# A change to a kernel

A Trainium2 kernel in raw Bass. Each change is traced through the code before it is run; then its result is given, and at the end why.

## The inputs

From the reference program:

~~~python
kernel_name = 'mk_xattn_ffn_d2_seqx_r4_43a457'
~~~

The reference program's inputs, by name, type and shape:

~~~text
x: float32 [16, 256, 256]
ctx_1024: float32 [16, 256, 256]
L0_xattn_igate_w: float32 [8, 768]
L0_xattn_igate_b: float32 [8]
L0_xattn_fgate_w: float32 [8, 768]
L0_xattn_fgate_b: float32 [8]
L0_xattn_ln_scale: float32 [256]
L0_ffn_gate_w: float32 [16, 256]
L0_ffn_Wg: float32 [16, 512, 256]
L0_ffn_Wu: float32 [16, 512, 256]
L0_ffn_Wd: float32 [16, 256, 512]
L0_ffn_Ws_g: float32 [512, 256]
L0_ffn_Ws_u: float32 [512, 256]
L0_ffn_Ws_d: float32 [256, 512]
L1_ffn_Wg: float32 [256, 8]
L1_ffn_bg: float32 [8]
L1_ffn_W1: float32 [8, 256, 1024]
L1_ffn_b1: float32 [8, 1024]
L1_ffn_W2: float32 [8, 1024, 256]
L1_ffn_b2: float32 [8, 256]
L1_ffn_gamma: float32 [256]
L1_ffn_beta: float32 [256]
~~~

## The kernel

This version passes the check below. Parts that the changes do not touch are left out, as marked.

~~~python
import numpy as np
import concourse.bass as bass
from concourse import mybir
from contextlib import ExitStack
FP = mybir.dt.float32
BF = mybir.dt.bfloat16
U32 = mybir.dt.uint32
I32 = mybir.dt.int32
FR = mybir.dt.float32r
ALU = mybir.AluOpType
ACT = mybir.ActivationFunctionType
AX = mybir.AxisListType
B, S, D, NH = 16, 256, 256, 8
# ... lines 14 to 23 left out
class Sig:
    def __init__(self, sem):
        self.sem, self.n, self.end, self.at = sem, 0, 0, {}
    def up(self, *key, by=1):
        self.n += by
        self.at[key] = self.n
        return self.sem, by
    def of(self, *key):
        if not self.end:
            return self.sem, 1
        return self.sem, self.at[key]
    def all(self):
        return self.sem, self.end or 1
class Bank:
    def __init__(self, t):
        self.t, self.until = t, None
    def take(self, sig, *key):
        was, self.until = self.until, (sig, key)
        return was[0].of(*was[1]) if was else None
class Turns:
    def __init__(self, banks):
        self.banks, self.i, self.got = banks, -1, {}
    def take(self, use, sig, *key):
        self.i = (self.i + 1) % len(self.banks)
        bank = self.banks[self.i]
        self.got[use] = bank.t
        return bank.t, bank.take(sig, *key)
    def of(self, *use):
        return self.got.get(use, self.banks[0].t)
# ... lines 53 to 59 left out
def build(nc, A, out):
    ctx = ExitStack()
    with ctx:
# ... lines 63 to 78 left out
        quad = ctx.enter_context(nc.psum_tensor("quad", [128, 4, 512], FP))
        banks = [Bank(quad[:, i, :]) for i in range(4)]
        banks += [Bank(ctx.enter_context(nc.psum_tensor(f"pb{i}", [128, 512], FP))) for i in range(4, 8)]
# ... lines 82 to 85 left out
        class Mem:
            def __init__(self):
                self.st = ExitStack()
            def sb(self, name, shape, dt=FP):
                return self.st.enter_context(nc.sbuf_tensor(name, shape, dt))
# ... lines 91 to 108 left out
        const_g = sig("const_pool")
        stage_done = sig("stage_done")
        M1 = Mem()
        gw0 = M1.sb("gw0", [128, 2, 6, 8])
        gw = M1.sb("gw", [128, 2, 4, 32])
        gb = M1.sb("gb", [128, 2])
        lns = M1.sb("lns", [128, D])
        rw = M1.sb("rw", [128, 2, E0])
        rth = M1.sb("rth", [128, 2, E0], FR)
        rtl = M1.sb("rtl", [128, 2, E0], FR)
        wsh = M1.sb("wsh", [128, 3, 1024], FR)
        wsl = M1.sb("wsl", [128, 3, 1024], FR)
# ... lines 121 to 124 left out
        cb = M1.ring("cb", 2, [128, 2, D])
        cT = M1.ring("cT", 8, [128, 2, S])
        qT = M1.ring("qT", 8, [128, 2, S])
        qsm = M1.ring("qsm", 2, [128, 2, 16])
        tsm = M1.ring("tsm", 2, [128, 2, 2, 16])
        Hh = M1.ring("hTh", 2, [128, 2, 512], FR)
        Hl = M1.ring("hTl", 2, [128, 2, 512], FR)
        x1 = M1.ring("x1", 6, [128, 2, D])
        MB = M1.ring("MB", 2, [128, NH, S])
        Dm = M1.ring("Dm", 2, [128, 2, NH, 128])
        V = M1.ring("V1", 2, [128, 2, NH, 33])
        wV = M1.ring("wV", 2, [128, NH, 33])
        KV = M1.ring("KV", 2, [128, 2, 4, 33])
# ... lines 138 to 147 left out
        gf = M1.sb("gf", [128, 512])
# ... lines 149 to 157 left out
        small_ld, ws_ld, rw_ld = sig("small_loaded"), sig("shared_w_loaded"), sig("router_w_loaded")
# ... lines 159 to 166 left out
        pe_prep, pe_att = sig("pe_prep"), sig("pe_attend")
        pe_tail, pe_ffn = sig("pe_tail"), sig("pe_shared")
        v_w, a_w = sig("dve_weights"), sig("act_weights")
        v_prep, v_att, v_tail = sig("dve_prep"), sig("dve_attend"), sig("dve_tail")
        v_ffn, v_rt = sig("dve_shared"), sig("dve_route")
        a_prep, a_att, a_tail = sig("act_prep"), sig("act_attend"), sig("act_tail")
# ... lines 173 to 191 stand in the diff
            pe.wait_ge(*const_g.of("stri"))
            def q_transposed(b):
                bank, was = misc.take(("q", b), a_prep, "qT", b)
# ... lines 195 to 202 left out
            def gates(g):
                bank, was = misc.take(("gate", g), v_prep, "rows", g)
# ... lines 205 to 219 left out
            def gate_cols(g):
# ... lines 221 to 229 left out
            def scores(b):
                if b:
                    pe.wait_ge(*a_att.of("O", b - 1))
                    pe.wait_ge(*v_att.of("Oa", b - 1))
                pe.wait_ge(*a_prep.of("qT", b))
                for c in range(2):
                    for k in range(2):
                        s0 = 256 * c + 128 * k
                        for r in range(4):
                            hs = slice(32 * r, 32 * r + 32)
# ... lines 240 to 270 stand in the diff
                if was:
                    pe.wait_ge(*was)
                pe.wait_ge(*v_tail.of(b, "Ht"))
# ... lines 274 to 278 left out
            def router(b):
                bank, was = misc.take(("lg", b), a_tail, "lg", b)
                if was:
                    pe.wait_ge(*was)
                if b == 0:
                    pe.wait_ge(*v_w.of("router"))
                pe.wait_ge(*v_tail.of(b, "Hl"))
                p = b // 2 % 2
                for c in range(2):
                    ts = slice(256 * (b % 2) + 128 * c, 256 * (b % 2) + 128 * c + 128)
                    n = 0
                    for a_, b_ in ((Hh, rth), (Hl, rth), (Hh, rtl)):
                        for k in range(2):
# ... lines 292 to 312 stand in the diff
                    pe.wait_ge(*was)
                if tt == 0:
                    pe.wait_ge(*g_ffn.of("hl", p, 3))
                n = 0
                for f in range(4):
                    for a_, b_ in ((hhs, wsh), (hhs, wsl), (hls, wsh)):
# ... lines 319 to 321 left out
                ins.then_inc(*pe_ffn.up("dn", p, tt))
            def scores_transposed(r):
                bank, was = misc.take(("sc", r), a_rt, "sc", r)
# ... lines 325 to 330 left out
            def picks_transposed(r):
                bank, was = misc.take(("ix", r), v_rt, "idx", r)
                if was:
                    pe.wait_ge(*was)
# ... lines 335 to 388 stand in the diff
            v.memset(epsc[:, :], R32 * 1e-6).then_inc(*v_w.up("eps"))
            def norm_x(b):
                s = qsm[b % 2]
# ... lines 392 to 401 left out
            def norm_q(b):
# ... lines 403 to 407 left out
            def forget_1(g):
# ... lines 409 to 413 left out
                v.scalar_tensor_tensor(out=r_e[:, :], in0=r_z[:, :], scalar=-1.0, in1=r_z[:, :],
                                       op0=ALU.mult, op1=ALU.min).then_inc(*v_prep.up("e", g))
            def forget_2(g):
                v.wait_ge(*a_prep.of("ln", g))
                v.scalar_tensor_tensor(out=r_z[:, :], in0=r_z[:, :], scalar=0.0, in1=r_l[:, :],
                                       op0=ALU.min, op1=ALU.subtract).then_inc(*v_prep.up("z", g))
                v.wait_ge(*v_prep.of("z", g))
                v.tensor_tensor_scan(r_cs[:, :], ones[:, 0:256], r_z[:, :], 0.0, ALU.mult, ALU.add).then_inc(*v_prep.up("cs", g))
                v.wait_ge(*v_prep.of("cs", g))
                v.tensor_tensor(r_a[:, :], r_ig[:, :], r_cs[:, :], ALU.subtract).then_inc(*v_prep.up("a", g))
                v.wait_ge(*v_prep.of("a", g))
                v.tensor_tensor_scan(r_M[:, :], r_a[:, :], r_a[:, :], -3.0e38, ALU.max, ALU.max).then_inc(*v_prep.up("M", g))
# ... lines 426 to 447 stand in the diff
                v.tensor_tensor(o, o, quad[:, 1, 0:264].rearrange("p (h d) -> p h d", h=8), ALU.add).then_inc(*v_att.up("Oa", b))
            def tail_heads(b):
                o, n_, s = Oo[b % 2], nn[b % 2], tsm[b % 2]
                v.wait_ge(*a_att.of("O", b))
                v.wait_ge(*v_att.of("Oa", b))
                v.scalar_tensor_tensor(out=n_[:, 0, :, :], in0=o[:, :, :, 32], scalar=-1.0, in1=o[:, :, :, 32],
                                       op0=ALU.mult, op1=ALU.max).then_inc(*v_tail.up(b, "abs"))
                v.wait_ge(*v_tail.of(b, "abs"))
                v.scalar_tensor_tensor(out=n_[:, 1, :, :], in0=n_[:, 0, :, :], scalar=R32 * 1e-6, in1=cols[b // 4 % 2][:, 2:4, heads(b)],
                                       op0=ALU.add, op1=ALU.max).then_inc(*v_tail.up(b, "max"))
                v.wait_ge(*v_tail.of(b, "max"))
                v.reciprocal(n_[:, 0, :, :], n_[:, 1, :, :]).then_inc(*v_tail.up(b, "rec"))
                v.wait_ge(*v_tail.of(b, "rec"))
# ... lines 461 to 479 left out
            def tail_residual(b):
# ... lines 481 to 496 left out
            def tail_norm(b):
# ... lines 498 to 505 left out
            def split_h(b):
                v.wait_ge(*a_tail.of("Hh", b))
                ts = slice(256 * (b % 2), 256 * (b % 2) + 256)
                v.tensor_tensor(Hl[b // 2 % 2][:, :, ts], misc.of("H", b)[:, :].rearrange("p (k t) -> p k t", k=2),
                                Hh[b // 2 % 2][:, :, ts], ALU.subtract).then_inc(*v_tail.up(b, "Hl"))
            def gate_up(p, f):
# ... lines 512 to 515 left out
                v.tensor_tensor(gf[:, :], gs[f % 2][:, :], banks[5].t[:, :], ALU.mult).then_inc(*v_ffn.up("gf", p, f))
            def add_down(p, tt):
# ... lines 518 to 522 left out
            def route_max(r):
# ... lines 524 to 528 left out
            def route_prob(r):
# ... lines 530 to 536 left out
            def route_pick(r, rounds=range(4)):
# ... lines 538 to 546 left out
            def route_rounds(r, rounds):
                for rd in rounds:
# ... lines 549 to 557 left out
                    else:
                        v.tensor_scalar(ixf[:, :], ix[:, :], bof[:, 0:1], None, ALU.add).then_inc(*v_rt.up("ixf", r))
            def route_lists(r):
                v.wait_ge(*pe_tail.of("ix", r))
                bank = misc.of("ix", r)
                for bl in range(8):
                    jj, bg = bl % 4, 2 * r + bl // 4
                    ps = slice(32 * jj, 32 * jj + 32)
# ... lines 566 to 650 stand in the diff
            def q_copy(b):
                a.wait_ge(*pe_prep.of("q", b))
                if b >= 8:
                    a.wait_ge(*pe_att.of("qKV", b - 8))
                a.copy(qT[b % 8][:, :, :], misc.of("q", b)[:, :].rearrange("p (k t) -> p k t", k=2)).then_inc(*a_prep.up("qT", b))
            def forget_log(g):
                a.wait_ge(*v_prep.of("e", g))
                a.activation(r_l[:, :], r_e[:, :], ACT.Exp).then_inc(*a_prep.up("exp", g))
                a.wait_ge(*a_prep.of("exp", g))
                a.activation(r_l[:, :], r_l[:, :], ACT.Ln, bias=ones[:, 0:1]).then_inc(*a_prep.up("ln", g))
            def forget_exp(g):
                a.wait_ge(*v_prep.of("t", g))
                a.activation(r_ee[:, :], r_t[:, :], ACT.Exp, scale=-1.0)
                a.activation(r_wf[:, 0:128], r_a[:, 0:128], ACT.Exp, bias=r_nM[:, 127:128])
                a.activation(r_wf[:, 128:256], r_nM[:, 128:256], ACT.Exp, bias=r_M[:, 127:128]).then_inc(*a_prep.up("wf", g))
            def cols_copy(g):
# ... lines 667 to 678 left out
            def v_copy(b):
# ... lines 680 to 685 left out
            def decay(b, c):
# ... lines 687 to 699 left out
            def o_copy(b):
                a.wait_ge(*pe_att.of("CV", b, 0))
                if b >= 2:
                    a.wait_ge(*v_tail.of(b - 2, "h"))
                a.copy(Oo[b % 2][:, 0, :, :], quad[:, 0, 0:264].rearrange("p (h d) -> p h d", h=8)).then_inc(*a_att.up("O", b))
            def h_copy(b):
# ... lines 706 to 711 left out
            def logits(b):
                a.wait_ge(*pe_tail.of("lg", b))
                a.copy(lgt[b // 8][:, :, b % 8, :], misc.of("lg", b)[:, 0:2 * E0].rearrange("p (c e) -> p c e", c=2)
                       ).then_inc(*a_tail.up("lg", b))
            def gelu(p, f):
                a.wait_ge(*pe_ffn.of("up", p, f, 0))
                if p or f >= 2:
                    a.wait_ge(*v_ffn.of("gf", *((p, f - 2) if f >= 2 else (p - 1, f + 2))))
                a.activation(gs[f % 2][:, :], banks[4].t[:, :], ACT.Gelu).then_inc(*a_ffn.up("gelu", p, f))
            def h_round(p, f):
                a.wait_ge(*v_ffn.of("gf", p, f))
                if f == 0 and p:
                    a.wait_ge(*pe_ffn.of("dn", p - 1, 3))
                a.copy(hhs[:, f, :], gf[:, :]).then_inc(*a_ffn.up("hh", p, f))
            def route_exp(r):
                l3 = lgt[r][:, :, :, :].rearrange("p c b e -> p (c b) e")
                a.wait_ge(*v_rt.of("sub", r))
                a.activation(l3, l3, ACT.Exp).then_inc(*a_rt.up("exp", r))
            def route_scores(r):
                a.wait_ge(*pe_tail.of("sc", r))
# ... lines 732 to 796 stand in the diff
            g.memset(gw[:, :, :, :], 0.0).then_inc(*const_g.up("gb0"))
            g.memset(ones[:, :], 1.0)
            g.memset(mhalf[:, :], -0.5).then_inc(*const_g.up("ones"))
            g.iota(pint[:, 0:1], [[0, 1]], base=0, channel_multiplier=1).then_inc(*const_g.up("pint"))
            for b in range(2):
                ins = g.memset(V[b][:, :, :, 32:33], 1.0)
            ins.then_inc(*const_g.up("V1"))
            g.wait_ge(*const_g.of("ones"))
            g.affine_select(out=ident[:, :], in_=ident[:, :], compare_op=ALU.not_equal, fill=1.0,
                            base=0, pattern=[[-1, 128]], channel_multiplier=1).then_inc(*const_g.up("id"))
            g.affine_select(out=hm4[:, :], in_=ones[:, 0:4], compare_op=ALU.is_ge, fill=0.0,
                            base=0, pattern=[[-32, 4]], channel_multiplier=1).then_inc(*const_g.up("hm0"))
# ... lines 809 to 820 left out
            def norm_x(b):
                g.wait_ge(*v_prep.of("ag", b))
                rsqrt(qsm[b % 2][:, :, :], g_prep, "r", b)
            def weigh_v(b):
# ... lines 825 to 828 left out
                g.tensor_tensor(wV[b % 2][:, :, :], V[b % 2][:, 0, :, :],
                                cols[b // 4 % 2][:, 4, heads(b)].unsqueeze(2).to_broadcast([128, 8, 33]), ALU.mult).then_inc(*g_att.up("wV", b))
            def causal(b, c):
# ... lines 832 to 834 left out
                g.affine_select(out=m, in_=m, compare_op=ALU.is_ge, fill=-1e30, base=0,
                                pattern=[[0, NH], [1, 128]], channel_multiplier=-1).then_inc(*g_att.up("M", b, c))
            def tail_h(b):
                g.wait_ge(*v_tail.of(b, "ha"))
                rsqrt(tsm[b % 2][:, 0, :, :], g_tail, "h", b)
            def tail_x(b):
                g.wait_ge(*v_tail.of(b, "xa"))
                rsqrt(tsm[b % 2][:, 1, :, :], g_tail, "x", b)
# ... lines 843 to 877 stand in the diff
                    sp.wait_ge(*pe_prep.of("q", b - 4))
                sp.dma_start(xp[b % 4][:, :, :], by_chunk(A["x"][rows(b), :])).then_inc(*xp_ld[b % 4].up(b, by=16))
            def ctxT_in(b):
                if b >= 8:
                    sp.wait_ge(*pe_att.of("S", b - 8))
                sp.dma_start(cT[b % 8][:, :, :], A["ctxT"][:, rows(b)].rearrange("(k p) t -> p k t", p=128)
                             ).then_inc(*cT_ld[b % 8].up(b, by=16))
            def ctx_in(b):
                if b >= 2:
                    sp.wait_ge(*pe_att.of("KV", b - 2))
                sp.dma_start(cb[b % 2][:, :, :], by_chunk(A["ctx"][rows(b), :])).then_inc(*cb_ld[b % 2].up(b, by=16))
            def residual_in(b):
                if b >= 2:
                    sp.wait_ge(*v_tail.of(b - 2, "x1"))
                sp.dma_start(xr[b % 2][:, :, :], by_chunk(A["x"][rows(b), :])).then_inc(*xr_ld[b % 2].up(b, by=16))
# ... lines 893 to 896 left out
            def max_in(b):
# ... lines 898 to 901 left out
                sp.dma_start(MB[b % 2][:, :, :].rearrange("p h t -> p (h t)"),
                             to_all(dM[b].rearrange("h t -> (h t)"), NH * S)).then_inc(*MB_ld[b % 2].up(b, by=16))
            def h_out(b):
                sp.wait_ge(*v_tail.of(b, "Ht"))
                sp.dma_start(by_chunk(dH[rows(b), :]), Ht[b % 2][:, :, :]).then_inc(*H_st[b % 2].up(b, by=16))
            for b in range(4):
                x_in(b)
            for t, w in enumerate((A["igate_w"], A["fgate_w"])):
                sp.dma_start(gw0[:, t, :, :], w.rearrange("k p h -> p k h")).then_inc(*small_ld.up("w", t, by=16))
            for b in range(2):
                ctxT_in(b)
            sp.wait_ge(*const_g.of("gb0"))
            for t, w in enumerate((A["igate_b"], A["fgate_b"])):
                for j in range(4):
# ... lines 916 to 954 stand in the diff
        M3 = Mem()
        W1 = M3.sb("W1", [128, E1, 2, H1])
# ... lines 957 to 976 left out
        def pe_stage2(pe):
# ... lines 978 to 1001 left out
            def down(x, tt):
# ... lines 1003 to 1027 left out
        def dve_stage2(v):
# ... lines 1029 to 1037 left out
            def gate_up(x, f):
                v.wait_ge(*a_ex.of("gelu", x, f))
                v.wait_ge(*pe_ex.of("up", x, f, 1))
                v.tensor_tensor(egf[f % 2][:, :], eg[f % 2][:, :], banks[2 + f % 2].t[:, :], ALU.mult).then_inc(*v_ex.up("gf", x, f))
# ... lines 1042 to 1060 left out
        def act_stage2(a):
# ... lines 1062 to 1073 left out
            def gelu(x, f):
                a.wait_ge(*pe_ex.of("up", x, f, 0))
                if x or f >= 2:
                    a.wait_ge(*v_ex.of("gf", *((x, f - 2) if f >= 2 else (x - 1, f + 2))))
                a.activation(eg[f % 2][:, :], banks[f % 2].t[:, :], ACT.Gelu).then_inc(*a_ex.up("gelu", x, f))
# ... lines 1079 to 1181 left out
        before = M4.sb("before", [128, NT + 1, 8])
# ... lines 1183 to 1204 left out
        def pe_stage3(pe):
# ... lines 1206 to 1238 left out
            def logits(j):
# ... lines 1240 to 1516 left out
        def sp_stage3(sp):
            def ctxT_in(j):
                if j >= 2:
                    sp.wait_ge(*pe_l1.of("S", 2 * j - 3))
                sp.dma_start(c3T[j % 2][:, :, :], A["ctxT"][:, pair_rows(j)].rearrange("(k p) t -> p k t", p=128)).then_inc(*ct_ld[j % 2].up(j, by=16))
# ... lines 1522 to 1939 left out
~~~

## The check

Each version is built for the chip and then run in the instruction-level simulator with its race detector on. The run must end, and the outputs must be finite and agree with the reference within bounds. A version can fail by a data race, a semaphore race, a deadlock, NaN or inf, wrong values, a read of memory that it has not written, or a refusal by the build. The simulator fills memory that was never written with NaN and refuses most reads of bytes that still belong to an earlier tile. The race detector takes semaphore waits and drains, with what follows from them, as order. Queue order serves between TensorE's matmuls and transposes, except in the row-tile case below; on another engine it does not order a compute instruction's write after an earlier compute instruction's read, whatever the distance. It also counts as data races, when nothing orders them, two engines on one PSUM bank and 32-partition quadrant, reads included; two matmuls from different row tiles of one tiling mode into one bank and quadrant; and two Pool instructions in which different Q7 cores both read or both write the same 16 partitions, the cores being counted from each operand's start partition. A wait on an engine's compute instruction covers its earlier compute instructions. Most reads of SBUF or PSUM bytes last written under another tensor's name are refused, padding included.

## Change 1, to the kernel above

~~~diff
--- before.py
+++ after.py
@@ -173,19 +173,11 @@
         a_ffn, a_rt = sig("act_shared"), sig("act_route")
         g_prep, g_att, g_tail, g_ffn = sig("pool_prep"), sig("pool_attend"), sig("pool_tail"), sig("pool_shared")
         misc = in_turn(banks[6:8])
-        CYCLES = range(-3, 10)
-        def pair(c):
-            return (2 * c, 2 * c + 1) if 0 <= c <= 7 else ()
-        def to_prep(c):
-            return (2 * c + 6, 2 * c + 7) if 0 <= 2 * c + 6 < B else ()
-        def to_gate(c):
-            return (c + 2) // 2 if c % 2 == 0 and 0 <= (c + 2) // 2 < 4 else None
-        def group_of(c):
-            return (c + 1) // 2 if c % 2 and 0 <= (c + 1) // 2 < 4 else None
-        def ffn(c):
-            return c - 2 if 0 <= c - 2 <= 7 else None
-        def routed(c):
-            return {4: 0, 8: 1}.get(c)
+        STEPS1 = range(-7, 20)
+        def seq(b):
+            return b if 0 <= b < B else None
+        def pair_of(p):
+            return p if 0 <= p < B // 2 else None
         def heads(b):
             return slice(32 * (b % 4), 32 * (b % 4) + 8)
         def pe_stage1(pe):
@@ -240,31 +232,22 @@
                             ins = pe.matmul(quad[:, r, s0:s0 + 128], cT[b % 8][hs, k, 128 * c:128 * c + 128],
                                             qT[b % 8][hs, k, 128 * c:128 * c + 128], start=True, stop=True)
                 ins.then_inc(*pe_att.up("S", b))
-            def values(b):
-                for c in range(2):
-                    for k in range(2):
-                        if c == 0:
-                            pe.wait_ge(*v_att.of("C", b, 1, 1))
-                        for hd in range(4):
-                            h = 4 * k + hd
-                            ins = pe.matmul(quad[:, c, 33 * h:33 * h + 33], Dm[b % 2][:, c, h, :], V[b % 2][:, c, h, :], start=True, stop=True)
-                    ins.then_inc(*pe_att.up("CV", b, c))
+            def values(b, c):
+                if c == 0:
+                    pe.wait_ge(*v_att.of("C", b, 1, 1))
+                for h in range(NH):
+                    ins = pe.matmul(quad[:, c, 33 * h:33 * h + 33], Dm[b % 2][:, c, h, :], V[b % 2][:, c, h, :], start=True, stop=True)
+                ins.then_inc(*pe_att.up("CV", b, c))
             def state(b):
-                bank, was = misc.take(("KV", b), v_att, "KV", b)
-                if was:
-                    pe.wait_ge(*was)
                 pe.wait_ge(*g_att.of("wV", b))
                 for k in range(2):
-                    ins = pe.matmul(bank[:, 132 * k:132 * k + 132], cb[b % 2][:, 0, 128 * k:128 * k + 128],
+                    ins = pe.matmul(quad[:, 2, 132 * k:132 * k + 132], cb[b % 2][:, 0, 128 * k:128 * k + 128],
                                     wV[b % 2][:, 4 * k:4 * k + 4, :], start=True, stop=True)
                 ins.then_inc(*pe_att.up("KV", b))
             def from_state(b):
-                bank, was = misc.take(("qKV", b), v_att, "O", b)
-                if was:
-                    pe.wait_ge(*was)
                 pe.wait_ge(*v_att.of("KV", b))
                 for k in range(2):
-                    ins = pe.matmul(bank[:, 132 * k:132 * k + 132], qT[b % 8][:, k, 128:256], KV[b % 2][:, k, :, :], start=True, stop=True)
+                    ins = pe.matmul(quad[:, 3, 132 * k:132 * k + 132], qT[b % 8][:, k, 128:256], KV[b % 2][:, k, :, :], start=True, stop=True)
                 ins.then_inc(*pe_att.up("qKV", b))
             def h_transposed(b):
                 bank, was = misc.take(("H", b), v_tail, b, "Hl")
@@ -292,21 +275,20 @@
                             ins = pe.matmul(bank[:, E0 * c:E0 * c + E0], a_[p][:, k, ts], b_[:, k, :], start=n == 0, stop=n == 5)
                             n += 1
                 ins.then_inc(*pe_tail.up("lg", b))
-            def up(p, f):
-                for m in range(2):
-                    if p or f:
-                        pe.wait_ge(*(a_ffn.of("gelu", *prev(p, f)) if m == 0 else v_ffn.of("gf", *prev(p, f))))
-                    if f == 0 and m == 0:
-                        pe.wait_ge(*v_tail.of(2 * p + 1, "Hl"))
-                        if p == 0:
-                            pe.wait_ge(*v_w.of("ws", 2))
-                    n = 0
-                    for w, x in ((wsh, Hh), (wsh, Hl), (wsl, Hh)):
-                        for k in range(2):
-                            ins = pe.matmul(banks[4 + m].t[:, :], w[:, m, 512 * k + 128 * f:512 * k + 128 * f + 128],
-                                            x[p % 2][:, k, :], start=n == 0, stop=n == 5)
-                            n += 1
-                    ins.then_inc(*pe_ffn.up("up", p, f, m))
+            def up(p, f, m):
+                if p or f:
+                    pe.wait_ge(*(a_ffn.of("gelu", *prev(p, f)) if m == 0 else v_ffn.of("gf", *prev(p, f))))
+                if f == 0 and m == 0:
+                    pe.wait_ge(*v_tail.of(2 * p + 1, "Hl"))
+                    if p == 0:
+                        pe.wait_ge(*v_w.of("ws", 2))
+                n = 0
+                for w, x in ((wsh, Hh), (wsh, Hl), (wsl, Hh)):
+                    for k in range(2):
+                        ins = pe.matmul(banks[4 + m].t[:, :], w[:, m, 512 * k + 128 * f:512 * k + 128 * f + 128],
+                                        x[p % 2][:, k, :], start=n == 0, stop=n == 5)
+                        n += 1
+                ins.then_inc(*pe_ffn.up("up", p, f, m))
             def down(p, tt):
                 bank, was = misc.take(("dn", p, tt), v_ffn, "ys", p, tt)
                 if was:
@@ -335,54 +317,78 @@
                 pe.wait_ge(*v_rt.of("ixf", r))
                 pe.transpose(bank[0:32, 0:128], ixf[:, :], ident[:, :])
                 pe.transpose(bank[0:32, 128:256], vals[:, :], ident[:, :]).then_inc(*pe_tail.up("ix", r))
-            for c in CYCLES:
-                bs, ps, late, g, p = pair(c), to_prep(c), pair(c - 1), group_of(c), ffn(c)
-                for i in range(2):
-                    if bs:
-                        scores(bs[i])
-                    if i == 1 and late:
-                        router(late[1])
-                    if i == 1 and routed(c - 2) is not None and bs:
-                        picks_transposed(routed(c - 2))
-                    if bs:
-                        state(bs[i])
-                    if p is not None and (c, i) != (9, 0):
-                        up(p, 2 * i)
-                    if bs:
-                        values(bs[i])
-                    if i == 0 and late:
-                        h_transposed(late[1])
-                    if bs:
-                        from_state(bs[i])
+            for s in STEPS1:
+                x, y, z, q = seq(s), seq(s - 1), seq(s - 2), seq(s + 7)
+                p, p1 = pair_of(s // 2 - 2), pair_of(s // 2 - 1)
+                if x is not None:
+                    scores(x)
+                if s % 2 == 0:
                     if p is not None:
-                        up(p, 2 * i + 1)
-                if g is not None and not bs:
-                    gate_cols(g)
-                if ps:
-                    q_transposed(ps[0])
-                if bs:
-                    h_transposed(bs[0])
-                if ps:
-                    q_transposed(ps[1])
-                if g is not None and bs:
-                    gate_cols(g)
-                if c == 8:
-                    scores_transposed(1)
-                    up(7, 0)
-                if c == 9:
-                    picks_transposed(1)
-                if p is not None:
-                    down(p, 0)
-                if bs:
-                    router(bs[0])
-                if p is not None:
-                    down(p, 1)
-                    down(p, 2)
-                    down(p, 3)
-                if c == 4:
-                    scores_transposed(0)
-                if to_gate(c) is not None:
-                    gates(to_gate(c))
+                        up(p, 2, 0)
+                    if z is not None:
+                        router(z)
+                    if p is not None:
+                        up(p, 2, 1)
+                    if x is not None:
+                        values(x, 0)
+                    if p is not None:
+                        up(p, 3, 0)
+                    if x is not None:
+                        state(x)
+                    if y is not None:
+                        h_transposed(y)
+                    if x is not None:
+                        values(x, 1)
+                    if p is not None:
+                        up(p, 3, 1)
+                    if q is not None:
+                        q_transposed(q)
+                    if x is not None:
+                        from_state(x)
+                    if s == 10:
+                        scores_transposed(0)
+                    if s == 16:
+                        router(15)
+                    if s == 18:
+                        picks_transposed(1)
+                    if p1 is not None:
+                        up(p1, 0, 0)
+                    if s % 4 == 0 and 0 <= s // 4 + 1 < 4:
+                        gates(s // 4 + 1)
+                else:
+                    if p is not None:
+                        down(p, 0)
+                    if s == 13:
+                        picks_transposed(0)
+                    if z is not None and z != 15:
+                        router(z)
+                    if p is not None:
+                        down(p, 1)
+                    if x is not None:
+                        values(x, 0)
+                    if p is not None:
+                        down(p, 2)
+                    if x is not None:
+                        state(x)
+                        values(x, 1)
+                    if p is not None:
+                        down(p, 3)
+                    if x is not None:
+                        from_state(x)
+                    if p1 is not None:
+                        up(p1, 0, 1)
+                    if y is not None:
+                        h_transposed(y)
+                    if p1 is not None:
+                        up(p1, 1, 0)
+                    if s == 17:
+                        scores_transposed(1)
+                    if q is not None:
+                        q_transposed(q)
+                    if s % 4 == 1 and 0 <= (s + 3) // 4 < 4:
+                        gate_cols((s + 3) // 4)
+                    if p1 is not None:
+                        up(p1, 1, 1)
         def prev(p, f):
             return (p, f - 1) if f else (p - 1, 3)
         def dve_stage1(v):
@@ -426,22 +432,22 @@
                 v.wait_ge(*v_prep.of("M", g))
                 v.tensor_scalar(r_nM[:, :], r_M[:, :], -1.0, None, ALU.mult).then_inc(*v_prep.up("nM", g))
                 v.tensor_tensor(r_t[:, :], r_cs[:, :], r_M[:, :], ALU.add).then_inc(*v_prep.up("t", g))
-            def weigh_scores(b):
-                v.wait_ge(*pe_att.of("S", b))
-                for c in range(2):
-                    v.wait_ge(*a_att.of("D", b, c))
-                    for k in range(2):
-                        s0 = 256 * c + 128 * k
-                        d = Dm[b % 2][:, c, 4 * k:4 * k + 4, :]
-                        v.tensor_tensor(d, quad[:, :, s0:s0 + 128], d, ALU.mult).then_inc(*v_att.up("C", b, c, k))
+            def weigh_scores(b, c):
+                if c == 0:
+                    v.wait_ge(*pe_att.of("S", b))
+                v.wait_ge(*a_att.of("D", b, c))
+                for k in range(2):
+                    s0 = 256 * c + 128 * k
+                    d = Dm[b % 2][:, c, 4 * k:4 * k + 4, :]
+                    v.tensor_tensor(d, quad[:, :, s0:s0 + 128], d, ALU.mult).then_inc(*v_att.up("C", b, c, k))
             def mask_state(b):
                 v.wait_ge(*pe_att.of("KV", b))
-                v.tensor_tensor(KV[b % 2][:, :, :, :], misc.of("KV", b)[:, 0:264].rearrange("p (k h d) -> p k h d", k=2, h=4),
+                v.tensor_tensor(KV[b % 2][:, :, :, :], quad[:, 2, 0:264].rearrange("p (k h d) -> p k h d", k=2, h=4),
                                 hm4[:, :].unsqueeze(1).unsqueeze(3).to_broadcast([128, 2, 4, 33]), ALU.mult).then_inc(*v_att.up("KV", b))
             def add_state(b):
                 v.wait_ge(*pe_att.of("qKV", b))
                 o = Oo[b % 2][:, 1, :, :]
-                v.tensor_tensor(o, misc.of("qKV", b)[:, 0:264].rearrange("p (h d) -> p h d", h=8),
+                v.tensor_tensor(o, quad[:, 3, 0:264].rearrange("p (h d) -> p h d", h=8),
                                 cols[b // 4 % 2][:, 5, heads(b)].unsqueeze(2).to_broadcast([128, 8, 33]), ALU.mult).then_inc(*v_att.up("O", b))
                 v.wait_ge(*v_att.of("O", b))
                 v.wait_ge(*pe_att.of("CV", b, 1))
@@ -566,85 +572,110 @@
                     v.tensor_copy(idxJ[ps, bg, :], bank[0:32, 16 * bl:16 * bl + 16])
                     ins = v.tensor_copy(wJ[ps, bg, :], bank[0:32, 128 + 16 * bl:128 + 16 * bl + 16])
                 ins.then_inc(*v_rt.up("idx", r))
-            for c in CYCLES:
-                bs, ps, late, g, p = pair(c), to_prep(c), pair(c - 1), group_of(c), ffn(c)
-                rt = routed(c)
-                if g is not None:
-                    forget_1(g)
-                if bs:
-                    weigh_scores(bs[0])
-                    mask_state(bs[0])
-                if g is not None:
-                    forget_2(g)
-                if p is not None:
-                    gate_up(p, 0)
-                for b in ps:
-                    norm_x(b)
-                if late:
-                    split_h(late[1])
-                if bs:
-                    add_state(bs[0])
-                for b in ps:
-                    norm_q(b)
-                if c == 9:
-                    route_pick(1, range(1))
-                if p is not None:
-                    gate_up(p, 1)
-                if c == 9:
-                    route_pick(1, range(1, 3))
-                if rt is not None:
-                    route_max(rt)
-                if routed(c - 2) is not None and bs:
-                    route_lists(routed(c - 2))
-                if bs:
-                    weigh_scores(bs[1])
-                    mask_state(bs[1])
-                    tail_heads(bs[0])
-                if p is not None:
-                    gate_up(p, 2)
-                if c == 9:
-                    route_pick(1, range(3, 4))
-                if bs:
-                    tail_residual(bs[0])
-                    add_state(bs[1])
-                    tail_norm(bs[0])
-                if p is not None:
-                    gate_up(p, 3)
-                if rt is not None:
-                    route_prob(rt)
-                if bs:
-                    tail_heads(bs[1])
-                    split_h(bs[0])
-                if p is not None and c < 9:
-                    add_down(p, 0)
-                if bs:
-                    tail_residual(bs[1])
-                if p is not None and c < 9:
-                    add_down(p, 1)
-                if bs:
-                    tail_norm(bs[1])
-                if p is not None and c < 9:
-                    add_down(p, 2)
-                    add_down(p, 3)
-                if routed(c - 1) is not None and bs:
-                    route_pick(routed(c - 1))
-                if c == 9:
-                    route_lists(1)
-                    for tt in range(4):
-                        add_down(7, tt)
-                if c == -3:
-                    v.wait_ge(*small_ld.all())
-                    v.wait_ge(*const_g.of("gb0"))
-                    v.tensor_copy(gw[:, :, 0:2, 0:8], gw0[:, :, 0:2, :])
-                    v.tensor_tensor(gw[:, :, 2:4, 0:8], gw0[:, :, 2:4, :], gw0[:, :, 4:6, :], ALU.add).then_inc(*v_w.up("gates"))
-                    v.wait_ge(*rw_ld.all())
-                    v.tensor_copy(rth[:, :, :], rw[:, :, :]).then_inc(*v_w.up("rth"))
-                    v.wait_ge(*v_w.of("rth"))
-                    v.tensor_tensor(rtl[:, :, :], rw[:, :, :], rth[:, :, :], ALU.subtract).then_inc(*v_w.up("router"))
-                if c == -2:
-                    for m in range(3):
-                        v.wait_ge(*a_w.of("ws", m))
-                        v.tensor_tensor(wsl[:, m, :], ws_raw(m), wsh[:, m, :], ALU.subtract).then_inc(*v_w.up("ws", m))
+            def gate_weights():
+                v.wait_ge(*small_ld.all())
+                v.wait_ge(*const_g.of("gb0"))
+                v.tensor_copy(gw[:, :, 0:2, 0:8], gw0[:, :, 0:2, :])
+                v.tensor_tensor(gw[:, :, 2:4, 0:8], gw0[:, :, 2:4, :], gw0[:, :, 4:6, :], ALU.add).then_inc(*v_w.up("gates"))
+            def other_weights():
+                v.wait_ge(*rw_ld.all())
+                v.tensor_copy(rth[:, :, :], rw[:, :, :]).then_inc(*v_w.up("rth"))
+                v.wait_ge(*v_w.of("rth"))
+                v.tensor_tensor(rtl[:, :, :], rw[:, :, :], rth[:, :, :], ALU.subtract).then_inc(*v_w.up("router"))
+                for m in range(3):
+                    v.wait_ge(*a_w.of("ws", m))
+                    v.tensor_tensor(wsl[:, m, :], ws_raw(m), wsh[:, m, :], ALU.subtract).then_inc(*v_w.up("ws", m))
+            norm_x(0)
+            for s in STEPS1:
+                x, y, q, qn = seq(s), seq(s - 1), seq(s + 7), seq(s + 8)
+                p, p1 = pair_of(s // 2 - 2), pair_of(s // 2 - 1)
+                g = (s + 3) // 4 if s % 4 == 1 and 0 <= (s + 3) // 4 < 4 else None
+                if s % 2 == 0:
+                    if x is not None:
+                        weigh_scores(x, 0)
+                        weigh_scores(x, 1)
+                    if s == 10:
+                        route_max(0)
+                    if s == 12:
+                        route_rounds(0, range(2, 4))
+                    if s == 18:
+                        route_pick(1, range(2))
+                    if y is not None:
+                        tail_residual(y)
+                    if p is not None:
+                        gate_up(p, 2)
+                    if s == 18:
+                        route_rounds(1, range(2, 4))
+                    if qn is not None:
+                        norm_x(qn)
+                    if y is not None:
+                        tail_norm(y)
+                    if x is not None:
+                        mask_state(x)
+                    if q is not None:
+                        norm_q(q)
+                    if y is not None:
+                        split_h(y)
+                    if s == 10:
+                        route_prob(0)
+                    if p is not None:
+                        gate_up(p, 3)
+                    if x is not None:
+                        add_state(x)
+                        tail_heads(x)
+                    if s == -6:
+                        gate_weights()
+                    if s == -4:
+                        other_weights()
+                else:
+                    if x is not None:
+                        weigh_scores(x, 0)
+                    if p is not None and s < 19:
+                        add_down(p, 0)
+                    if x is not None:
+                        weigh_scores(x, 1)
+                    if g is not None:
+                        forget_1(g)
+                    if s == 17:
+                        route_max(1)
+                    if y is not None:
+                        tail_residual(y)
+                    if p is not None and s < 19:
+                        add_down(p, 1)
+                    if g is not None:
+                        forget_2(g)
+                    if qn is not None:
+                        norm_x(qn)
+                    if x is not None:
+                        mask_state(x)
+                    if y is not None:
+                        tail_norm(y)
+                    if p is not None and s < 19:
+                        add_down(p, 2)
+                    if q is not None:
+                        norm_q(q)
+                    if s == 17:
+                        route_prob(1)
+                    if x is not None:
+                        add_state(x)
+                    if p is not None and s < 19:
+                        add_down(p, 3)
+                    if p1 is not None:
+                        gate_up(p1, 0)
+                    if s == 11:
+                        route_pick(0, range(2))
+                    if s == 13:
+                        route_lists(0)
+                    if y is not None:
+                        split_h(y)
+                    if x is not None:
+                        tail_heads(x)
+                    if p1 is not None:
+                        gate_up(p1, 1)
+                    if s == 19:
+                        route_lists(1)
+                        for tt in range(4):
+                            add_down(7, tt)
         def ws_raw(m):
             return Dm[(1, 1, 0)[m]][:, (0, 1, 0)[m], :, :].rearrange("p h t -> p (h t)")
         def act_stage1(a):
@@ -732,65 +763,73 @@
                 if r:
                     a.wait_ge(*v_rt.of("ixf", r - 1))
                 a.copy(sc[0][:, :], misc.of("sc", r)[:, 0:256]).then_inc(*a_rt.up("sc", r))
-            for c in CYCLES:
-                bs, ps, late, g, p, nx = pair(c), to_prep(c), pair(c - 1), group_of(c), ffn(c), pair(c + 1)
-                rt = routed(c)
-                if g is not None:
-                    forget_log(g)
-                if p is not None:
-                    gelu(p, 0)
-                    h_round(p, 0)
-                if bs:
-                    o_copy(bs[0])
-                if late:
-                    h_copy(late[1])
-                if p is not None:
-                    gelu(p, 1)
-                    h_round(p, 1)
-                if late:
-                    logits(late[1])
-                if p is not None:
-                    gelu(p, 2)
-                if nx:
-                    v_copy(nx[0])
-                if p is not None:
-                    h_round(p, 2)
-                if bs:
-                    o_copy(bs[1])
-                if p is not None:
-                    gelu(p, 3)
-                    h_round(p, 3)
-                if g is not None:
-                    forget_exp(g)
-                if rt is not None:
-                    route_exp(rt)
-                if c == 8:
-                    route_scores(1)
-                if g is not None and not bs:
-                    cols_copy(g)
-                if ps:
-                    q_copy(ps[0])
-                if bs:
-                    h_copy(bs[0])
-                if ps:
-                    q_copy(ps[1])
-                if g is not None and bs:
-                    cols_copy(g)
-                if nx:
-                    v_copy(nx[1])
-                    decay(nx[0], 0)
-                if bs:
-                    logits(bs[0])
-                if nx:
-                    decay(nx[0], 1)
-                    decay(nx[1], 0)
-                    decay(nx[1], 1)
-                if c == 4:
-                    route_scores(0)
-                if c == -2:
-                    for m in range(3):
-                        a.wait_ge(*ws_ld.all())
-                        a.copy(wsh[:, m, :], ws_raw(m)).then_inc(*a_w.up("ws", m))
+            for s in STEPS1:
+                x, xn, y, z, q = seq(s), seq(s + 1), seq(s - 1), seq(s - 2), seq(s + 7)
+                p, p1 = pair_of(s // 2 - 2), pair_of(s // 2 - 1)
+                g = (s + 3) // 4 if s % 4 == 1 and 0 <= (s + 3) // 4 < 4 else None
+                if xn is not None:
+                    decay(xn, 0)
+                if s % 2 == 0:
+                    if p is not None:
+                        gelu(p, 2)
+                    if z is not None:
+                        logits(z)
+                    if s == 10:
+                        route_exp(0)
+                    if p is not None:
+                        h_round(p, 2)
+                    if x is not None:
+                        o_copy(x)
+                    if p is not None:
+                        gelu(p, 3)
+                    if y is not None:
+                        h_copy(y)
+                    if xn is not None:
+                        v_copy(xn)
+                    if q is not None:
+                        q_copy(q)
+                    if p is not None:
+                        h_round(p, 3)
+                    if s == 16:
+                        logits(15)
+                    if p1 is not None:
+                        gelu(p1, 0)
+                    if xn is not None:
+                        decay(xn, 1)
+                    if s == 10:
+                        route_scores(0)
+                    if s == -4:
+                        for m in range(3):
+                            a.wait_ge(*ws_ld.all())
+                            a.copy(wsh[:, m, :], ws_raw(m)).then_inc(*a_w.up("ws", m))
+                else:
+                    if z is not None and z != 15:
+                        logits(z)
+                    if g is not None:
+                        forget_log(g)
+                    if x is not None:
+                        o_copy(x)
+                    if xn is not None:
+                        decay(xn, 1)
+                        v_copy(xn)
+                    if s == 17:
+                        route_exp(1)
+                    if g is not None:
+                        forget_exp(g)
+                    if p1 is not None:
+                        h_round(p1, 0)
+                    if y is not None:
+                        h_copy(y)
+                    if p1 is not None:
+                        gelu(p1, 1)
+                    if s == 17:
+                        route_scores(1)
+                    if q is not None:
+                        q_copy(q)
+                    if g is not None:
+                        cols_copy(g)
+                    if p1 is not None:
+                        h_round(p1, 1)
         def pool_stage1(g):
             g.memset(ident[:, :], 0.0).then_inc(*const_g.up("id0"))
             g.memset(gb[:, :], 0.0)
@@ -843,35 +882,38 @@
             def split_up(p, f):
                 g.wait_ge(*a_ffn.of("hh", p, f))
                 g.tensor_tensor(hls[:, f, :], gf[:, :], hhs[:, f, :], ALU.subtract).then_inc(*g_ffn.up("hl", p, f))
-            for c in CYCLES:
-                bs, ps, p, nx = pair(c), to_prep(c), ffn(c), pair(c + 1)
-                if p is not None:
-                    split_up(p, 0)
-                for b in ps:
-                    norm_x(b)
-                if p is not None:
-                    split_up(p, 1)
-                if bs:
-                    tail_h(bs[0])
-                if p is not None:
-                    split_up(p, 2)
-                if bs:
-                    tail_x(bs[0])
-                if p is not None:
-                    split_up(p, 3)
-                if nx:
-                    causal(nx[0], 0)
-                    causal(nx[0], 1)
-                if bs:
-                    tail_h(bs[1])
-                if nx:
-                    weigh_v(nx[0])
-                    causal(nx[1], 0)
-                if bs:
-                    tail_x(bs[1])
-                if nx:
-                    causal(nx[1], 1)
-                    weigh_v(nx[1])
+            norm_x(0)
+            for s in STEPS1:
+                xn, xm, y, qn = seq(s + 1), seq(s + 2), seq(s - 1), seq(s + 8)
+                p, p1 = pair_of(s // 2 - 2), pair_of(s // 2 - 1)
+                if y is not None:
+                    tail_h(y)
+                if s % 2 == 0:
+                    if p is not None:
+                        split_up(p, 1)
+                        split_up(p, 2)
+                    if y is not None:
+                        tail_x(y)
+                    if qn is not None:
+                        norm_x(qn)
+                    if xm is not None:
+                        causal(xm, 0)
+                    if p is not None:
+                        split_up(p, 3)
+                    if xm is not None:
+                        causal(xm, 1)
+                else:
+                    if y is not None:
+                        tail_x(y)
+                    if qn is not None:
+                        norm_x(qn)
+                    if xm is not None:
+                        causal(xm, 0)
+                        causal(xm, 1)
+                    if p1 is not None:
+                        split_up(p1, 0)
+                if xn is not None:
+                    weigh_v(xn)
         def sp_stage1(sp):
             def x_in(b):
                 if b >= 4:
@@ -916,39 +958,34 @@
                     sp.dma_start(gb[32 * j:32 * j + 8, t:t + 1], w.rearrange("(n a) -> n a", a=1)).then_inc(*small_ld.up("b", t, j, by=16))
             sp.dma_start(lns[:, :], to_all(A["ln_scale"], D)).then_inc(*small_ld.up("ln", by=16))
             sp.dma_start(rw[:, :, :], A["gate_w"].rearrange("(k p) e -> p k e", p=128)).then_inc(*rw_ld.up("rw", by=16))
-            for c in CYCLES:
-                bs, nx, g, p = pair(c), pair(c + 1), group_of(c), ffn(c)
-                if c == -3:
-                    for b in (2, 3):
+            for s in STEPS1:
+                y, p = seq(s - 1), pair_of(s // 2 - 2)
+                g = (s + 3) // 4 if s % 4 == 1 and 0 <= (s + 3) // 4 < 4 else None
+                if s == -7:
+                    for b in range(2, 5):
                         ctxT_in(b)
                     for m, (w, k) in enumerate((("Ws_g", 2), ("Ws_u", 2), ("Ws_d", 4))):
                         sp.dma_start(ws_raw(m).rearrange("p (k f) -> p k f", k=k),
                                      A[w].rearrange("(k p) f -> p k f", p=128)).then_inc(*ws_ld.up(m, by=16))
-                if nx:
-                    ctx_in(nx[0])
                 if g is not None:
                     max_out(g)
-                if nx:
-                    max_in(nx[0])
-                    max_in(nx[1])
-                if c > -3:
-                    for b in to_prep(c + 1):
-                        ctxT_in(b)
-                        x_in(b)
-                if nx:
-                    ctx_in(nx[1])
-                if bs:
-                    h_out(bs[0])
-                if nx:
-                    residual_in(nx[0])
-                    residual_in(nx[1])
-                if p is not None:
+                if seq(s + 2) is not None:
+                    max_in(s + 2)
+                if seq(s + 1) is not None:
+                    ctx_in(s + 1)
+                if seq(s) is not None:
+                    residual_in(s)
+                if s > -4 and seq(s + 8) is not None:
+                    ctxT_in(s + 8)
+                if 4 <= s + 10 < B:
+                    x_in(s + 10)
+                if y is not None:
+                    h_out(y)
+                if s % 2 and p is not None:
                     for tt in range(4):
                         r0 = 512 * p + 128 * tt
                         sp.wait_ge(*v_ffn.of("ys", p, tt))
                         sp.dma_start(dACC[r0:r0 + 128, :], ys[tt % 2][:, :]).then_inc(*acc_st[tt % 2].up(p, tt, by=16))
-                if bs:
-                    h_out(bs[1])
             for s in (*acc_st, *H_st):
                 sp.wait_ge(*s.all())
         M1.st.close()
~~~

### Trace

1. The hunks, in order.
 - Helpers: `CYCLES` (two batches a trip) becomes `STEPS1 = range(-7, 20)` (one batch a step), with `seq` and `pair_of`.
 - PE helpers: `values(b)` becomes `values(b, c)`. `state` and `from_state` move from `misc` banks to `quad[:, 2, 0:264]` and `quad[:, 3, 0:264]`, and their two takes go. `up` is split by `m`.
 - PE loop: new order, with `values(x, 0)` now before `state(x)`.
 - DVE helpers: `weigh_scores(b, c)`; `mask_state` and `add_state` read quad banks 2 and 3.
 - DVE loop: new order, with the weights moved to s = -6 and s = -4.
 - ACT, Pool and SP loops: new orders of `decay`, `v_copy`, `causal`, `weigh_v` and the DMAs.

2. Does `state(b)` in quad bank 2 overwrite scores that DVE still needs? Scores fill columns 0:512 of all four banks. `values(b, 0)` first does `pe.wait_ge(*v_att.of("C", b, 1, 1))`, the last `weigh_scores` product, which covers the earlier three. In both step kinds `values(x, 0)` stands before `state(x)` on PE, so every score has been read. `from_state` comes later still and waits `v_att.of("KV", b)`.

3. Are these banks free before the next scores? `scores(b)` waits `a_att.of("O", b - 1)`, ACT's read of bank 0, and `v_att.of("Oa", b - 1)`. On DVE, Oa follows `mask_state` (bank 2) and the first multiply of `add_state` (bank 3). A wait on Oa covers both. The bank is a 2 KiB bank of 512 fp32, and 264 columns fit in it.

4. Collisions inside one batch: ACT `o_copy` reads bank 0 after CV(b,0), while PE then writes banks 1, 2 and 3. DVE reads bank 2 after KV(b), with PE then in bank 1 or 3. It reads bank 3 after qKV, and bank 1 after CV(b,1). No PE write to those banks follows before the next `scores`. The data operands of each DVE instruction include one PSUM tensor, which is legal.

5. Which waits did the old order carry for `values`? It reads `Dm[b % 2]` and `V[b % 2]`. Dm is written in place by DVE before C(b,1,1). V is filled by `v_copy(b)` on ACT, and column 32 by Pool's memset. `values` itself waits only C(b,1,1). Before the change, `state(bs[i])` stood before `values(bs[i])`, and its `pe.wait_ge(*g_att.of("wV", b))` waits for Pool's `weigh_v`, which reads V[b%2][:, 0]. That wait supplied the V order. ACT also had `v_copy(nx[0])` before `decay(nx[0], 0)`, so D(b,1) covered V as well.

6. What covers V now? The chain is `values(b, 0)` ← C(b,1,1) ← DVE `a_att.of("D", b, 1)` ← ACT `decay(b, 1)`. In an even step ACT issues `v_copy(xn)` and later `decay(xn, 1)`: odd batches are covered. In an odd step the text is `decay(xn, 1)` then `v_copy(xn)`: for even batches D(b,1) is signalled by an instruction ahead of the V copy, so it says nothing about the copy.

7. A late trip, s = 8, x = 8: `v_copy(8)` is at s = 7, followed there by `gelu(p1, 1)` with p1 = 7//2-1 = 2. PE at s = 8 has p = 2 and runs `up(2, 2, 0)` before `values(8, 0)`, waiting `a_ffn.of("gelu", 2, 1)`. That gelu is after `v_copy(8)` on ACT, so V is covered. This holds for s ≥ 4.

8. s = 2, x = 2: p = -1 is absent. PE runs `router(0)` first, waiting `v_tail.of(0, "Hl")`. DVE's `split_h(0)` waits `a_tail.of("Hh", 0)`, signalled by `h_copy(0)` in ACT's step 1, after `v_copy(2)`. Covered.

9. s = 0, x = 0: ACT at s = -1 has xn = 0 and q = 6: `decay(0, 0)`, `decay(0, 1)`, `v_copy(0)`, `q_copy(6)`. PE at s = 0: y, z and p are absent, so it runs `scores(0)` (waiting qT(0), made at s = -7) and then `values(0, 0)`. PE at s = -1 only has `q_transposed(6)`, whose take waits on a reader two takes back, from s = -3 or -2, all before ACT's step -1. No wait on PE reaches `v_copy(0)`.

10. Could DVE carry it? At s = -1 DVE runs `norm_x(7)` and `norm_q(6)`. Pool at s = -1 does `norm_x(7)`, then `causal(1, ...)`, then `weigh_v(0)`, so rsqrt signals for 6 or 7 precede `weigh_v(0)`. At s = 0 `weigh_scores` waits S(0), D(0,0) and D(0,1). Pool's `causal(0, c)`, which `decay` may wait on, is in s = -2. Nothing there follows `v_copy(0)`. The bodies of `v_copy` and `decay` are left out, but a wait inside either cannot make an earlier decay follow a later copy on the same queue.

11. So the matmul of `values(0, 0)` reads `V[0][:, 0, h, :]` while ACT's copy into the same bytes is unordered with it. `wV(0)` is waited only in `state(0)`, after it. In time, four DVE products lie between D(0,1) and C(0,1,1), so the copy probably lands first and the values would be finite. The detector goes by waits, not by time.

12. Cycles, briefly: at an even step, PE `up(p, 3, 0)` needs gelu(p,2), early on ACT. `up(p, 3, 1)` needs gf(p,2), which DVE issues before `mask_state`. `up(p1, 0, 0)` needs Hl(2·p1+1) = Hl(y), whose `h_transposed(y)` is earlier on PE. At an odd step `up(p1, 0, 1)` needs gf(p1-1,3), from the even step. No cycle appears in the printed lines.

13. Weighing: the quad moves close by C(b,1,1) and Oa. The reorder of `values` ahead of `state`, together with `decay(xn, 1)` ahead of `v_copy(xn)` in odd steps, leaves batch 0 with no order between the ACT write of V[0] and the PE read. That is present on every schedule, and a data race is the forecast. A NaN read would need the copy to be later than the four products.

Verdict before the run: it fails with a data race (chance of passing: 12 in 100).

### Result

The version failed with a data race.

~~~text
RaceCondition: Single-core race (core 0)
READ(V10) without proper synchronization with prior op WRITE(V10) which is Activation instruction #34, but this READ is only synchronized with Activation instructions through #33.
Prior Instruction I-14576 : ACT TensorCopy wait:S[const_pool]>=5 out=[dt.float32@V10_set:[[528, 128], [33, 16], [1, 32]]] in=[dt.float32@cb0_set:[[512, 128], [1, 512]]]  update:S[act_attend]++1
Current Instruction I-159 :  PE Matmult wait:S[dve_attend]>=4 out=[dt.float32@quad_set:[[2048, 128], [1, 33]]] in=[dt.float32@V10_set:[[528, 128], [1, 33]], dt.float32@Dm0_set:[[2048, 128], [1, 128]]] start_tensor_calc=True stop_tensor_calc=True tile_size=(128, 128) tile_position=(0, 0) 
~~~

## Trying a fix

Steps 6 and 9 found it: Activation #34 is `v_copy(0)`, #33 is `decay(0, 1)`, and I-159 reads V10 on `dve_attend` >= 4. Separately, at s = 13 `down(4, 1)` waits for `route_lists(0)`, queued behind `add_down(4, 1)`: a deadlock, contrary to step 12.

~~~diff
--- before.py
+++ after.py
@@ -641,4 +641,6 @@
                     if y is not None:
                         tail_residual(y)
+                    if s == 13:
+                        route_lists(0)
                     if p is not None and s < 19:
                         add_down(p, 1)
@@ -665,6 +667,4 @@
                     if s == 11:
                         route_pick(0, range(2))
-                    if s == 13:
-                        route_lists(0)
                     if y is not None:
                         split_h(y)
@@ -811,6 +811,6 @@
                         o_copy(x)
                     if xn is not None:
+                        v_copy(xn)
                         decay(xn, 1)
-                        v_copy(xn)
                     if s == 17:
                         route_exp(1)
~~~

D(b,1) now follows the V copy, so C(b,1,1) carries it to `values`. The copy's context load precedes D's use in the next step. At s = 13 the misc takes are dn0, ix, lg, dn1, so dn1 reuses the ix bank; reading the lists before `add_down(4, 1)` breaks that cycle, and `picks_transposed(0)` needs only earlier work. The remaining risk is a wait in left-out bodies that the new schedule no longer satisfies. Chance of passing: 77 in 100.

The patched version passed the check.

The pass confirms that D(b,1), signalled after the V copy, orders `values`; the patched version was not run on a chip. The swap on ACT cures the race and gives up only the odd steps' second `decay` going ahead of `v_copy`. No run tested the `route_lists(0)` move alone. "a deadlock" was stated as fact, but it rests on a wait in `add_down` that is left out, so it is likely, not shown.

## Why change 1 failed

The rule comes from the check: a wait on an engine's compute instruction covers that instruction and its earlier compute instructions, never a later one on the same queue. Before the change at least two things protected the read: the wait on `g_att.of("wV", b)` in `state`, ahead of `values` on PE, and `v_copy(nx[0])` ahead of the decays on ACT.

A chip is exposed too. The Trainium skill's architecture overview says that engines run in parallel and that unsynced access to the same memory is a real hazard. The two DVE products that follow the wait on D(0,1) may hide it in time, but nothing guarantees that (not run).

The trace in hindsight. The forecast before the first run was right, with the real cause. Steps 6 and 9 decided it, and the result confirms both.

Step 12 is doubtful where it says "No cycle appears in the printed lines." At s = 13, p = 4, PE takes the two `misc` banks for `down(4, 0)`, `picks_transposed(0)`, `router(11)`, `down(4, 1)`. The last reuses the picks' bank and waits `v_rt` "idx" 0. DVE issues `route_lists(0)` only after `add_down(4, 1)`, whose left-out body presumably waits `down(4, 1)`. That is a likely deadlock, but no run showed it: the race was reported first, and the patched version had the lists moved already.

Step 10 leaned on left-out bodies, and step 11's "probably lands first" is a guess. Step 11's count, which step 13 repeats, is false: only the two products of `weigh_scores(0, 1)` must lie between D(0,1) and C(0,1,1), because the two of `weigh_scores(0, 0)` wait only S(0) and D(0,0).

To carry over. When a consumer is moved ahead of a neighbour whose wait covered one of its operands, trace that operand's writer to a wait that still reaches it, especially for the first batch. When takes from a two-bank rotation are reordered, check that each bank's reader is not queued behind work that needs the take two places later.
